# A change to a kernel

A Trainium2 kernel in raw Bass. Each change is traced through the code before it is run; then its result is given, and at the end why.

## The inputs

From the reference program:

~~~python
kernel_name = 'mk_gnn_preln_d2_gnn_r32_00f11a'
~~~

The reference program's inputs, by name, type and shape:

~~~text
x: float32 [3125, 256]
src: int32 [53125]
dst: int32 [53125]
edge_attr_64: float32 [53125, 64]
edge_weight: float32 [53125]
L0_gnn_w1: float32 [64, 256]
L0_gnn_b1: float32 [256]
L0_gnn_w2: float32 [256, 256]
L0_gnn_b2: float32 [256]
L0_gnn_ln_w: float32 [256]
L0_gnn_ln_b: float32 [256]
L0_gnn_wq: float32 [256, 256]
L0_gnn_bq: float32 [256]
L0_gnn_wk: float32 [256, 256]
L0_gnn_bk: float32 [256]
L0_gnn_wv: float32 [256, 256]
L0_gnn_bv: float32 [256]
L0_gnn_wo: float32 [256, 256]
L0_gnn_bo: float32 [256]
L0_gnn_gate: float32 [1]
L1_gnn_W: float32 [256, 256]
L1_gnn_a_l: float32 [1, 4, 64]
L1_gnn_a_r: float32 [1, 4, 64]
~~~

## The kernel

This version passes the check below. Parts that the changes do not touch are left out, as marked.

~~~python
from contextlib import ExitStack
import numpy as np
import concourse.bass as bass
from concourse import mybir
ALU = mybir.AluOpType
ACT = mybir.ActivationFunctionType
AX = mybir.AxisListType
DVE = mybir.EngineType.DVE
PE = mybir.EngineType.PE
ACT_ENGINE = mybir.EngineType.Activation
F32 = mybir.dt.float32
BF16 = mybir.dt.bfloat16
I32 = mybir.dt.int32
P = 128
EPS = 1e-5
BIG = 2.0 ** 100
NEW = 2.0 ** 110
FAR = 2.0 ** 120
SLOPE = 0.2
TINY = 1e-16
AHEAD = 2
class Step:
    def __init__(self, k, u, unroll, total):
        self.k, self.u, self.unroll, self.total = k, u, unroll, total
    def back(self, d):
        return Step(self.k, self.u - d, self.unroll, self.total)
    @property
    def n(self):
        return self.k * self.unroll + self.u
    def real(self):
        return not isinstance(self.k, int) or 0 <= self.n < self.total
    def first(self, count):
        return isinstance(self.k, int) and self.n < count
    def slot(self, ring):
        return self.u % ring
    def turn(self, ring):
        return self.k * (self.unroll // ring) + self.u // ring
def run(eng, total, unroll, lag, body):
    head = min(-(-(lag + max(unroll, 4)) // unroll), total // unroll)
    tail = total // unroll
    def turn(k, steps):
        for u in range(steps):
            body(Step(k, u, unroll, total))
    for k in range(head):
        turn(k, unroll)
    if tail > head:
        with eng.Fori(head, tail) as k:
            turn(k, unroll)
    for k in range(tail, -(-(total + lag) // unroll)):
        turn(k, min(unroll, total + lag - k * unroll))
def gnn_kernel(nc, x, src, dst, edge_attr_64, edge_weight, w1, b1, w2, b2, ln_w, ln_b, wq, bq, wk, bk,
               wv, bv, wo, bo, gate, W, a_l, a_r, out):
    N, H = x.shape
    E, RBF = edge_attr_64.shape
# ... lines 55 to 57 left out
    HE = HD1 + 1
    NT = -(-N // P)
    NLAST = N - (NT - 1) * P
    COLS = 16
    NBLK = -(-E // (P * COLS))
    CC = NBLK * COLS
    REST = E - (NBLK - 1) * P * COLS
    RP, RR = REST // COLS, REST % COLS
    QUADS = CC // 4
    GJ = 2
    GE = GJ * P
    NG = (E + NT * (GE - 1)) // GE
    NG = -(-NG // 4) * 4
    NS = NG * GE
    MINUSED = -(-E // GE)
    REC = H + 4
    KVX = 3 * H
    HR = NH1 * HE
    HP = HR + NH1
    ROW1 = HP + 3 * NH1 // 2
    SKIP = 65536.0
    BG = 4
    NB = NG // BG
    ME = BG + 1
    PARTS = 3 * NH1
    assert NS < SKIP and N < NT * P and QUADS % 8 == 0 and NT % 5 == 0 and NT % 4 == 1
    rec_dram = nc.dram_tensor("sorted_edges", [NS + NT * GE, REC], F32, kind="Internal").ap()
    kvx_dram = nc.dram_tensor("node_kvx", [N, KVX], F32, kind="Internal").ap()
    row1_dram = nc.dram_tensor("node_row1", [N, ROW1], F32, kind="Internal").ap()
    with ExitStack() as ctx:
        def sb(name, shape, dt=F32):
            return ctx.enter_context(nc.sbuf_tensor(name, shape, dt))
        def sem(name):
            return ctx.enter_context(nc.semaphore(name))
# ... lines 92 to 140 left out
        def carve(n):
            v = arena[:, at[0]:at[0] + n]
            at[0] += n
            assert at[0] <= arena_n, at[0]
            return v
# ... lines 146 to 193 left out
        idxB = sb("idxB", [P, 8, GJ], I32)
        srcB = sb("srcB", [P, 8, GJ])
        behind = NT * (H + NH1 * HE)
        oneh = work[:, behind:behind + 8 * GJ * P].rearrange("p (s c n) -> p s c n", s=8, c=GJ)
        behind += 8 * GJ * P
        onehT = work[:, behind:behind + 2 * GJ * P].rearrange("p (s c n) -> p s c n", s=2, c=GJ)
        away = sb("away", [P, 2, GJ, P])
        sc = sb("sc", [P, 2, GJ, NH0])
        smax = sb("smax", [P, 2, GJ])
        pe_ = sb("pe_", [P, 2, GJ, NH0])
        psum_ = sb("psum_", [P, 2, GJ])
        prec = sb("prec", [P, GJ])
        attn = sb("attn", [P, GJ, NH0])
        gmx = sb("gmx", [P, 2, NH1, ME])
        seen = sb("seen", [P, NH1, ME, ME])
        mfw = sb("mfw", [P, NH1, ME])
        zz = sb("zz", [P, BG + 1, NH1])
        hmx = sb("hmx", [P, 2, 2, BG + 1, NH1])
        mdiff = sb("mdiff", [P, 2, NH1])
        mscale = sb("mscale", [P, 2, NH1])
        ez = sb("ez", [P, BG * GJ, NH1])
        el = sb("el", [P, BG * GJ, NH1])
        es = sb("es", [P, BG * GJ, NH1])
        em = sb("em", [P, 2, BG * GJ, NH1])
        ew = sb("ew", [P, 2, BG * GJ, NH1])
        idxC = sb("idxC", [P, 4, BG, GJ], I32)
        srcC = sb("srcC", [P, 4, BG, GJ])
        selcol = sb("selcol", [P, NH1])
        sel = sb("sel", [P, NH1, P], BF16)
        ps = ctx.enter_context(nc.psum_tensor("ps", [P, 8, 512], F32))
        tr = (ps[:, 0, 0:2 * P], ps[:, 7, 0:2 * P])
        trh = (ps[0:PARTS, 0, 2 * P:4 * P], ps[0:PARTS, 7, 2 * P:4 * P])
        S = {}
        def s(name):
            if name not in S:
                S[name] = sem(name)
            return S[name]
        block = ctx.enter_context(nc.Block())
        def alone(eng):
            eng.sem_inc(s("waited_" + ("pool" if eng is nc.gpsimd else "dve")), 1)
        def tiles_of(eng, k, lag, count=8):
            _, values = nc.values_load_multi_w_load_instructions(
                gt_i[0:1, bass.ds(k * 8 + (16 - lag), count)], engines=(eng,), min_val=0, max_val=NT - 1,
                skip_runtime_bounds_check_because="the table's values are bounded by the minimum with NT - 1")
            return values
        def tiles16(eng, k, lag, half):
            _, values = nc.values_load_multi_w_load_instructions(
                gt_i[0:1, bass.ds(k * 16 + (16 - lag + 8 * half), 8)], engines=(eng,), min_val=0, max_val=NT - 1,
                skip_runtime_bounds_check_because="the table's values are bounded by the minimum with NT - 1")
            return values
        def rows_in(r):
            return s(f"kvx_in{r}") if r < 8 else s(f"scattered{r - 8}")
        def rows_base(r):
            return 32 * (NG // 8) if r < 8 else 16 * 4 * (QUADS // 8)
        def batch(st):
            return Step(st.k, st.u // BG, 16 // BG, NB)
        def heads_of(rows, st):
            return rows[:, st.slot(4), :].rearrange("p (h d) -> p h d", d=HE)[:, :, 0:HD1]
        def kvx_g(st):
            r = st.slot(8)
            return kvx_low[:, r, :, :] if r < 4 else kvx_high[:, r - 4, :, :]
        def row_bc(v, n):
            return v.partition_broadcast(P)
        @block.sync
        def _(sp):
            def chunks(w):
                return w.rearrange("(c p) n -> p c n", p=P)
            sp.wait_ge(s("edge_fill"), 3)
            whole = (NBLK - 1) * P * COLS
            for t, v in ((src_i, src), (dst_i, dst), (cut_in, edge_weight)):
                tv = t[:, :].rearrange("p (b j) -> p b j", j=COLS)
                sp.dma_start(tv[:, 0:NBLK - 1, :],
                             v[0:whole].rearrange("(b p j) -> p b j", p=P, j=COLS)).then_inc(s("edges_in"), 16)
                sp.dma_start(tv[0:RP, NBLK - 1, :],
                             v[whole:whole + RP * COLS].rearrange("(p j) -> p j", j=COLS)).then_inc(s("edges_in"), 16)
                sp.dma_start(tv[RP:RP + 1, NBLK - 1, 0:RR],
                             v[whole + RP * COLS:E].rearrange("(p j) -> p j", p=1)).then_inc(s("edges_in"), 16)
            sp.wait_ge(s("x_fill"), 1)
            sp.dma_start(xs[:, 0:NT - 1, :], x[0:(NT - 1) * P, :].rearrange("(t p) n -> p t n", p=P)).then_inc(s("x_in"), 16)
            sp.dma_start(xs[0:NLAST, NT - 1, :], x[(NT - 1) * P:N, :]).then_inc(s("x_in"), 16)
            for i, w in enumerate((wk, wv, wq)):
                sp.dma_start(wqkv[:, :, i * H:(i + 1) * H], chunks(w)).then_inc(s("w_in"), 16)
            for i, v in enumerate((bk, bv, bq)):
                sp.dma_start(bqkv[:, i * H:(i + 1) * H], row_bc(v, H)).then_inc(s("w_in"), 16)
            for t, v in ((b2_bc, b2), (lnw_bc, ln_w), (lnb_bc, ln_b), (bo_bc, bo)):
                sp.dma_start(t[:, :], row_bc(v, H)).then_inc(s("w_in"), 16)
            for t, v in ((al_bc, a_l), (ar_bc, a_r)):
                sp.dma_start(t[:, :], row_bc(v.rearrange("a h d -> (a h d)"), H)).then_inc(s("w_in"), 16)
            for t, w in ((w2_sb, w2), (wo_sb, wo), (W_sb, W)):
                sp.dma_start(t[:, :, :], chunks(w)).then_inc(s("w_in"), 16)
            for half in range(2):
                sp.dma_start(w1_sb[half * RBF:(half + 1) * RBF, :], w1[:, :]).then_inc(s("w_in"), 16)
            with nc.allow_non_contiguous_dma(reason="256 values, once"):
                sp.dma_start(b1_sb[:, :], b1.rearrange("(c p) -> p c", p=P)).then_inc(s("w_in"), 16)
            sp.dma_start(gate_bc[:, :], row_bc(gate, 1)).then_inc(s("w_in"), 16)
            sp.wait_ge(s("const"), 3)
            sp.dma_start(rec_dram[MINUSED * GE:NS, :].rearrange("(g p j) n -> p g (j n)", p=P, j=GJ),
                         zrows[:, :].unsqueeze(1).to_broadcast([P, NG - MINUSED, GJ * REC])).then_inc(s("zeroed"), 16)
            def load_rbf(st):
                if not st.first(2):
                    sp.wait_ge(s("rbf_used"), 4 * st.n - 4)
                sp.dma_start(rbf[:, st.slot(2), :, :],
                             edge_attr_64[bass.ds(st.n * (P * COLS), P * COLS), :].rearrange(
                                 "(p j) n -> p j n", j=COLS)).then_inc(s(f"rbf_in{st.slot(2)}"), 16)
            for i in range(2):
                load_rbf(Step(0, i, 2, NBLK - 1))
            def store_kvx(st):
                i = st.n
                sp.wait_ge(s("xn_ready"), i + 1)
                sp.wait_ge(s("kv_ready"), i + 1)
                rows = NLAST if isinstance(i, int) and i == NT - 1 else P
                sp.dma_start(kvx_dram[bass.ds(i * P, rows), :], kvx_st[0:rows, st.slot(4), :]).then_inc(
                    s(f"kvx_out{st.slot(4)}"), 16)
                g = sp.value_load(zg_i[0:1, bass.ds(i, 1)], min_val=0, max_val=NG + NT - 1)
                sp.dma_start(rec_dram[bass.ds(g * GE, GE), :].rearrange("(p j) n -> p (j n)", j=GJ),
                             zrows[:, :]).then_inc(s("zeroed"), 16)
            sp.wait_ge(s("zg_ready"), 1)
            run(sp, NT, 4, 0, lambda st: store_kvx(st) if st.real() else None)
            for i in range(2, NBLK - 1):
                load_rbf(Step(i // 2, i % 2, 2, NBLK - 1))
            last = (NBLK - 1) % 2
            sp.wait_ge(s("rbf_used"), 4 * (NBLK - 1) - 4)
            sp.dma_start(rbf[0:RP, last, :, :],
                         edge_attr_64[whole:whole + RP * COLS, :].rearrange("(p j) n -> p j n", j=COLS)).then_inc(
                             s(f"rbf_in{last}"), 16)
            sp.dma_start(rbf[RP:RP + 1, last, 0:RR, :],
                         edge_attr_64[whole + RP * COLS:E, :].rearrange("(p j) n -> p j n", p=1)).then_inc(
                             s(f"rbf_in{last}"), 16)
            for r in range(8):
                sp.wait_ge(s(f"scattered{r}"), 16 * 4 * (QUADS // 8))
            def load_rec(st):
                if not st.first(8):
                    sp.wait_ge(s("msgP_ready"), st.n - 7)
                sp.dma_start(recB[:, st.slot(8), :, :].rearrange("p c n -> p (c n)"),
                             rec_dram[bass.ds(st.n * GE, GE), :].rearrange("(p j) n -> p (j n)", j=GJ)).then_inc(
                                 s(f"rec_in{st.slot(8)}"), 16)
            run(sp, NG, 8, 0, load_rec)
            def store_row1(st):
                i = st.n
                sp.wait_ge(s("row1_ready"), i + 1)
                rows = NLAST if isinstance(i, int) and i == NT - 1 else P
                sp.dma_start(row1_dram[bass.ds(i * P, rows), 0:HR], row1[0:rows, st.slot(4), :]).then_inc(
                    s(f"row1_out{st.slot(4)}"), 16)
            run(sp, NT, 4, 0, lambda st: store_row1(st) if st.real() else None)
            sp.wait_ge(s("hr_parts"), 1)
            sp.dma_start(row1_dram[0:(NT - 1) * P, HR:ROW1].rearrange("(t p) n -> p t n", p=P),
                         hrp[:, 0:NT - 1, :]).then_inc(s("hr_out"), 16)
            sp.dma_start(row1_dram[(NT - 1) * P:N, HR:ROW1], hrp[0:NLAST, NT - 1, :]).then_inc(s("hr_out"), 16)
            for i in range(0, NT - 1, 4):
                sp.wait_ge(s("out_ready"), i + 4)
                sp.dma_start(out[i * P:(i + 4) * P, :].rearrange("(t p) n -> p t n", p=P),
                             xs[:, i:i + 4, :]).then_inc(s("out_stored"), 16)
            sp.wait_ge(s("out_ready"), NT)
            sp.dma_start(out[(NT - 1) * P:N, :], xs[0:NLAST, NT - 1, :]).then_inc(s("out_stored"), 16)
            sp.wait_ge(s("out_stored"), 16 * (NT // 4 + 1))
        @block.gpsimd
        def _(pool):
            pool.memset(src_i[:, :], NT * P + P).then_inc(s("edge_fill"), 1)
            pool.memset(dst_i[:, :], 0).then_inc(s("edge_fill"), 1)
            pool.memset(cut_in[:, :], 0.0).then_inc(s("edge_fill"), 1)
            pool.memset(xs[:, NT - 1, :], 0.0).then_inc(s("x_fill"), 1)
            pool.iota(iota1[:, :], [[1, P]], base=1, channel_multiplier=0,
                      allow_small_or_imprecise_dtypes=True).then_inc(s("iota"), 1)
            pool.iota(row_no[:, :], [[0, 1]], base=1, channel_multiplier=1,
                      allow_small_or_imprecise_dtypes=True).then_inc(s("iota"), 1)
            pool.iota(iota_g[:, :], [[1, NG]], base=0, channel_multiplier=0,
                      allow_small_or_imprecise_dtypes=True).then_inc(s("iota"), 1)
            pool.memset(ones[:, :], 1.0).then_inc(s("const"), 1)
            pool.memset(gt_i[:, :], 0).then_inc(s("gt_fill"), 1)
            pool.memset(zrows[:, :], 0.0).then_inc(s("const"), 1)
            pool.memset(meta_in[:, :, :], 0.0).then_inc(s("const"), 1)
            def residual(st):
                i = st.n
                pool.wait_ge(s("h_ready"), i + 1)
                alone(pool)
                pool.tensor_tensor(xs[:, bass.ds(i, 1), :].rearrange("p a n -> p (a n)"),
                                   xs[:, bass.ds(i, 1), :].rearrange("p a n -> p (a n)"),
                                   hq[:, bass.ds(i, 1), :].rearrange("p a n -> p (a n)"), ALU.add).then_inc(
                                       s("xh"), 1)
            run(pool, NT, 5, 0, residual)
            pool.wait_ge(s("w_in"), 16 * 19)
            def affine(st):
                i = st.n
                xn = kvx_st[:, st.slot(4), 2 * H:3 * H]
                pool.wait_ge(s("xn_norm"), i + 1)
                alone(pool)
                pool.tensor_tensor(xn, xn, lnw_bc[:, :], ALU.mult).then_inc(s("xn_w"), 1)
                pool.wait_ge(s("xn_w"), i + 1)
                alone(pool)
                pool.tensor_tensor(xn, xn, lnb_bc[:, :], ALU.add).then_inc(s("xn_ready"), 1)
            run(pool, NT, 4, 0, lambda st: affine(st) if st.real() else None)
            pool.wait_ge(s("pos_ready"), 1)
            pool.memset(acc0[:, :, :], 0.0).then_inc(s("acc0_zero"), 1)
            pool.wait_ge(s("zeroed"), 16 * (NT + 1))
            def scatter(st):
                st = st.back(2)
                if not st.real():
                    return
                pool.wait_ge(s("idxA_ready"), st.n + 1)
                pool.wait_ge(s("rows_cut"), st.n + 1)
                alone(pool)
                for c in range(4):
                    pool.indirect_dma_start(
                        rec_dram[:, :], bass.IndirectOffsetOnAxis(ap=idxA[:, st.slot(8), c:c + 1], axis=0),
                        recA[:, st.slot(8), c, :], None, bounds_check=NS - 1, oob_is_err=False).then_inc(
                            s(f"scattered{st.slot(8)}"), 16)
            run(pool, QUADS, 8, 2, scatter)
            for r in range(4):
                pool.wait_ge(s(f"kvx_out{r}"), 16 * ((NT - r + 3) // 4))
            for r in range(8):
                pool.wait_ge(s(f"scattered{r}"), 16 * 4 * (QUADS // 8))
            def gather0(st):
                pool.wait_ge(s("idxB_ready"), st.n + 1)
                if not st.first(8):
                    pool.wait_ge(s("msgP_ready"), st.n - 7)
                    pool.wait_ge(s("msgA_ready"), st.n - 7)
                alone(pool)
                for j in range(GJ):
                    pool.indirect_dma_start(
                        kvx_g(st)[:, j, :], None, kvx_dram[:, :],
                        bass.IndirectOffsetOnAxis(ap=idxB[:, st.slot(8), j:j + 1], axis=0)).then_inc(
                            s(f"kvx_in{st.slot(8)}"), 16)
            run(pool, NG, 8, 0, gather0)
            pool.wait_ge(s("msgA_ready"), NG)
            pool.wait_ge(s("msgP_ready"), NG)
            pool.memset(acc1[:, :, :], 0.0).then_inc(s("acc1_zero"), 1)
            pool.memset(gmx[:, :, :, 0:1], -BIG).then_inc(s("acc1_zero"), 1)
            pool.memset(hrT[:, :, :], 0.0).then_inc(s("acc1_zero"), 1)
            pool.wait_ge(s("acc0_done"), NG)
            for r in range(4):
                pool.memset(row1[:, r, :].rearrange("p (h d) -> p h d", d=HE)[:, :, HD1:HE], 1.0).then_inc(
                    s("row1_fill"), 1)
            pool.memset(zeros, 0.0).then_inc(s("row1_fill"), 1)
            def products(st):
                i, r = st.n, st.slot(2)
                if not st.first(2):
                    pool.wait_ge(s("hl_ready"), i - 1)
                pool.wait_ge(s("row1_ready"), i + 1)
                alone(pool)
                pool.tensor_tensor(hal[:, r, :].rearrange("p (h d) -> p h d", d=HD1), heads_of(row1, st),
                                   al_bc[:, :].rearrange("p (h d) -> p h d", d=HD1), ALU.mult).then_inc(s("hal"), 1)
            run(pool, NT, 4, 0, lambda st: products(st) if st.real() else None)
            for r in range(4):
                pool.wait_ge(s(f"row1_out{r}"), 16 * ((NT - r + 3) // 4))
            pool.wait_ge(s("hr_out"), 32)
            def gather1(st):
                if not st.real():
                    return
                if st.u % BG == 0:
                    pool.wait_ge(s("idxC_ready"), batch(st).n + 1)
                if not st.first(16):
                    pool.wait_ge(s("msg1_ready"), st.n - 15)
                alone(pool)
                for j in range(GJ):
                    pool.indirect_dma_start(
                        row1_g[:, st.slot(16), j, :], None, row1_dram[:, :],
                        bass.IndirectOffsetOnAxis(ap=idxC[:, batch(st).slot(4), st.u % BG, j:j + 1], axis=0)).then_inc(
                            rows_in(st.slot(16)), 16)
            run(pool, NG, 16, 0, gather1)
        @block.scalar
        def _(act):
            act.wait_ge(s("var"), 1)
            act.activation(rstd[:, :], rstd[:, :], ACT.Sqrt).then_inc(s("std"), 1)
            act.wait_ge(s("nmr"), 1)
            def relu_h(st):
                i = st.n
                act.activation(hq[:, bass.ds(i, 1), :].rearrange("p a n -> p (a n)"),
                               xs[:, bass.ds(i, 1), :].rearrange("p a n -> p (a n)"), ACT.Relu,
                               bias=nmr[:, bass.ds(i, 1)], scale=rstd[:, bass.ds(i, 1)]).then_inc(s("h_ready"), 1)
            run(act, NT, 5, 0, relu_h)
            act.wait_ge(s("var"), 2)
            act.activation(rstd[:, :], rstd[:, :], ACT.Sqrt).then_inc(s("std"), 1)
            act.wait_ge(s("nmr"), 2)
            def node0(st):
                b = st.back(2)
                if b.real():
                    act.wait_ge(s("xn_tr"), b.n + 1)
                    if not b.first(2):
                        act.wait_ge(s("qkv_mm"), b.n - 1)
                    act.copy(xnT[:, b.slot(2), :, :], tr[b.slot(2)].rearrange(
                        "p (c e) -> p c e", c=2)).then_inc(s("xnT"), 1)
                if st.real():
                    i, r = st.n, st.slot(4)
                    if not st.first(4):
                        act.wait_ge(s(f"kvx_out{r}"), 16 * st.turn(4))
                    act.activation(kvx_st[:, r, 2 * H:3 * H], hq[:, bass.ds(i, 1), :].rearrange("p a n -> p (a n)"),
                                   ACT.Identity, bias=nmr[:, bass.ds(i, 1)], scale=rstd[:, bass.ds(i, 1)]).then_inc(
                                       s("xn_norm"), 1)
            run(act, NT, 4, 2, node0)
            act.wait_ge(s("pos_ready"), 1)
            def mlp(st):
                if st.real():
                    if not st.first(8):
                        act.wait_ge(s(f"scattered{st.slot(8)}"), 64 * st.turn(8))
                    act.copy(idxA[:, st.slot(8), :], pos_i[:, bass.ds(st.n * 4, 4)]).then_inc(s("idxA_ready"), 1)
                c = st.back(2)
                st = st.back(1)
                if st.real():
                    act.wait_ge(s("hid_mm"), st.n + 1)
                    if not st.first(2):
                        act.wait_ge(s("row_mm"), 2 * st.n - 2)
                    for m in range(2):
                        bank = 1 + 2 * st.slot(2)
                        act.activation(hidT[:, st.slot(2), m, :, :], ps[:, bank:bank + 2, m * 256:m * 256 + 256],
                                       ACT.Silu, bias=b1_sb[:, m:m + 1]).then_inc(s("hidT"), 1)
                if c.real():
                    act.wait_ge(s("metaA_ready"), c.n + 1)
                    for t in range(2):
                        act.wait_ge(s("recA_ready"), 2 * c.n + t + 1)
                        for i in (2 * t, 2 * t + 1):
                            row = recA[:, c.slot(8), i, :]
                            ins = act.activation(row[:, 0:H], row[:, 0:H], ACT.Copy, scale=row[:, H:H + 1])
                    ins.then_inc(s("rows_cut"), 1)
            run(act, QUADS, 8, 2, mlp)
            def one_hot_away(st, src_ready, away_ready):
                act.wait_ge(src_ready, st.n + 1)
                for j in range(GJ):
                    act.activation(away[:, st.slot(2), j, :], iota1[:, :], ACT.Abs, bias=srcB[:, st.slot(8), j:j + 1],
                                   scale=-1.0).then_inc(away_ready, 1)
            def one_hot_near(st, away_ready, made, used):
                act.wait_ge(away_ready, 2 * st.n + 2)
                if not st.first(8):
                    act.wait_ge(used, st.n - 7)
                act.activation(oneh[:, st.slot(8), :, :], away[:, st.slot(2), :, :], ACT.Relu, bias=1.0,
                               scale=-1.0).then_inc(made, 1)
            def layer0(f):
                if f.real():
                    r8 = f.slot(8)
                    act.wait_ge(s(f"rec_in{r8}"), 16 * f.turn(8) + 16)
                    if not f.first(8):
                        act.wait_ge(s(f"kvx_in{r8}"), 32 * f.turn(8))
                    act.copy(idxB[:, r8, :], recB[:, r8, :, H + 2]).then_inc(s("idxB_ready"), 1)
                    act.copy(srcB[:, r8, :], recB[:, r8, :, H + 1]).then_inc(s("srcB_ready"), 1)
                    act.copy(meta_s[:, bass.ds(f.n, 1), :, :].rearrange("p a c n -> p (a c) n"),
                             recB[:, r8, :, H + 1:H + 3]).then_inc(s("meta_s"), 1)
                st = f.back(AHEAD)
                e = st.back(4)
                if e.real():
                    act.wait_ge(s("sc_ready"), e.n + 1)
                    if not e.first(2):
                        act.wait_ge(s("attn"), e.n - 1)
                    r = e.slot(2)
                    for j in range(GJ):
                        ins = act.activation(pe_[:, r, j, :], sc[:, r, j, :], ACT.Exp, bias=smax[:, r, j:j + 1],
                                             accum_out=psum_[:, r, j:j + 1])
                    ins.then_inc(s("exp0"), 1)
                if st.real():
                    one_hot_away(st, s("srcB_ready"), s("away0"))
                    one_hot_near(st, s("away0"), s("oneh0"), s("agg0_ready"))
                c = st.back(1)
                if c.real():
                    act.wait_ge(s("oneh_tr0"), c.n + 1)
                    if not c.first(2):
                        act.wait_ge(s("qe_ready"), c.n - 1)
                    r = c.slot(2)
                    act.copy(onehT[:, r, :, :], tr[r].rearrange("p (c e) -> p c e", c=GJ)).then_inc(s("onehT0"), 1)
                a = st.back(3)
                if a.real():
                    act.wait_ge(s("qk_sum"), a.n + 1)
                    for j in range(GJ):
                        v = sc[:, a.slot(2), j, :]
                        ins = act.activation(v, v, ACT.Copy, scale=recB[:, a.slot(8), j, H + 3:H + 4])
                    ins.then_inc(s("qk_cut"), 1)
            run(act, NG, 8, 7 + AHEAD, layer0)
            def copy_aT(st):
                act.wait_ge(s("a_tr"), st.n + 1)
                if not st.first(2):
                    act.wait_ge(s("wo_mm"), st.n - 1)
                act.copy(aT[:, st.slot(2), :, :], tr[st.slot(2)].rearrange(
                    "p (c e) -> p c e", c=2)).then_inc(s("aT"), 1)
            run(act, NT, 2, 0, lambda st: copy_aT(st) if st.real() else None)
            act.wait_ge(s("var"), 3)
            act.activation(rstd[:, :], rstd[:, :], ACT.Sqrt).then_inc(s("std"), 1)
            act.wait_ge(s("nmr"), 3)
            def node1(st):
                if st.real():
                    i, r = st.n, st.slot(2)
                    if not st.first(2):
                        act.wait_ge(s("h2_tr"), i - 1)
                    act.activation(h2[:, r, :], xs[:, bass.ds(i, 1), :].rearrange("p a n -> p (a n)"), ACT.Relu,
                                   bias=nmr[:, bass.ds(i, 1)], scale=rstd[:, bass.ds(i, 1)]).then_inc(s("h2"), 1)
                b = st.back(1)
                if b.real():
                    act.wait_ge(s("h2_tr"), b.n + 1)
                    if not b.first(2):
                        act.wait_ge(s("w_mm"), b.n - 1)
                    act.copy(aT[:, b.slot(2), :, :], tr[b.slot(2)].rearrange(
                        "p (c e) -> p c e", c=2)).then_inc(s("h2T"), 1)
                c = st.back(2)
                if c.real():
                    act.wait_ge(s("w_mm"), c.n + 1)
                    if not c.first(4):
                        act.wait_ge(s(f"row1_out{c.slot(4)}"), 16 * c.turn(4))
                        act.wait_ge(s("hl_ready"), c.n - 3)
                    act.copy(heads_of(row1, c), ps[:, 1 + c.slot(2), 0:H].rearrange("p (h d) -> p h d", d=HD1)).then_inc(
                        s("h2c"), 1)
            run(act, NT, 4, 2, node1)
            act.wait_ge(s("meta_s"), NG)
            act.wait_ge(s("row1_ready"), NT)
            act.wait_ge(s("hl_ready"), NT)
            act_tiles = {}
            def indices(f):
                if not f.first(4):
                    act.wait_ge(s("hrT_mm"), BG * f.n - 3 * BG)
                m = meta_s[:, bass.ds(f.n * BG, BG), :, :]
                act.copy(idxC[:, f.slot(4), :, :], m[:, :, :, 1]).then_inc(s("idxC_ready"), 1)
                act.copy(srcC[:, f.slot(4), :, :], m[:, :, :, 0]).then_inc(s("srcC_ready"), 1)
            for i in range(2):
                indices(Step(0, i, 4, NB))
            def layer1(st):
# ... lines 604 to 642 left out
                e = b.back(3)
                if g == 0 and e.real():
                    r = e.slot(2)
                    act.wait_ge(s("em"), e.n + 1)
# ... lines 647 to 655 left out
        def _(dve):
            made = [0]
            def link(ins):
                made[0] += 1
                ins.then_inc(s("chain"), 1)
                dve.wait_ge(s("chain"), made[0])
# ... lines 662 to 670 left out
            def tile(t, i):
                return t[:, bass.ds(i, 1), :].rearrange("p a n -> p (a n)")
            def aggregate(turn):
                dve.wait_ge(s("row_stats"), turn * NT)
                for i in range(NT):
                    ins = dve.bn_aggr(mv[:, i, :], st6[:, i, :])
                link(ins)
            def stats(turn, source, ready):
                def one(st):
                    if ready is not None:
                        dve.wait_ge(ready, st.n + 1)
                    dve.bn_stats(tile(st6, st.n), tile(source, st.n)).then_inc(s("row_stats"), 1)
                run(dve, NT, 5, 0, one)
                aggregate(turn)
            def rstds(n):
                dve.tensor_scalar(rstd[:, :], mv[:, :, 1], EPS, None, ALU.add).then_inc(s("var"), 1)
                dve.wait_ge(s("std"), n)
                link(dve.reciprocal(rstd[:, :], rstd[:, :]))
                dve.scalar_tensor_tensor(nmr[:, :], mv[:, :, 0], -1.0, rstd[:, :], ALU.mult, ALU.mult).then_inc(
                    s("nmr"), 1)
                dve.wait_ge(s("nmr"), n)
# ... lines 692 to 742 left out
            def slots(c):
                part = rank[:, :, bass.ds(c * COLS, COLS)]
                yield dve.tensor_tensor(part, part, off[:, :].unsqueeze(2).to_broadcast([P, NT, COLS]),
                                        ALU.add).then_inc(s("slot_steps"), 1)
                dve.wait_ge(s("slot_steps"), 2 * c + 1)
                yield dve.tensor_tensor(part, part, oh[:, :, bass.ds(c * COLS, COLS)], ALU.mult).then_inc(
                    s("slot_steps"), 1)
                dve.wait_ge(s("slot_steps"), 2 * c + 2)
                yield dve.reduce_sum(pos_f[:, bass.ds(c * COLS, COLS)], part.rearrange("p b c -> p c b"),
                                     axis=AX.X).then_inc(s("slots"), 1)
            def node0(st):
                i, r = st.n, st.slot(2)
                steps = slots(i)
                next(steps)
                dve.wait_ge(s("qkv_mm"), i + 1)
                dve.tensor_tensor(kvx_st[:, st.slot(4), 0:2 * H], ps[:, 1 + r, :], bqkv[:, 0:2 * H],
                                  ALU.add).then_inc(s("kv_ready"), 1)
                next(steps)
                dve.wait_ge(s("xh"), i + 1)
                dve.tensor_tensor(tile(hq, i), ps[:, 3 + r, 0:H], bqkv[:, 2 * H:3 * H], ALU.add).then_inc(
                    s("q_ready"), 1)
                next(steps)
# ... lines 765 to 771 left out
            def mlp(st):
# ... lines 773 to 780 left out
                if st.real():
                    r = st.slot(8)
                    if not st.first(8):
                        dve.wait_ge(s(f"scattered{r}"), 64 * st.turn(8))
                    dve.tensor_copy(recA[:, r, :, H:REC], meta_in[:, bass.ds(st.n * 4, 4), :]).then_inc(
                        s("metaA_ready"), 1)
# ... lines 787 to 799 left out
            def heads(v):
                return v.rearrange("p c (h d) -> p c h d", d=HD0)
            tiles = {}
            def layer0(st):
                a, b, c = st.back(3), st.back(4), st.back(6)
                if a.real():
                    ra, na = a.slot(2), a.n
                    dve.wait_ge(s("qe_ready"), na + 1)
                    dve.wait_ge(s(f"kvx_in{a.slot(8)}"), 32 * a.turn(8) + 32)
                    dve.tensor_tensor(prod[:, :, :], ps[:, 1 + ra, :].rearrange("p (c n) -> p c n", c=GJ),
                                      kvx_g(a)[:, :, 0:H], ALU.mult).then_inc(s("qk"), 1)
# ... lines 811 to 847 left out
            def node1(st):
                if st.real():
                    i = st.n
                    dve.wait_ge(s("wo_mm"), i + 1)
                    dve.tensor_tensor(tile(xs, i), tile(xs, i), ps[:, 1 + st.slot(2), 0:H], ALU.add).then_inc(s("x1"), 1)
                st = st.back(1)
                if st.real():
                    dve.wait_ge(s("x1"), st.n + 1)
                    dve.bn_stats(tile(st6, st.n), tile(xs, st.n)).then_inc(s("row_stats"), 1)
# ... lines 857 to 859 left out
            def node2(st):
# ... lines 861 to 870 left out
                if a.real():
                    dve.wait_ge(s("isnan"), a.n + 1)
                    alone(dve)
                    dve.copy_predicated(row, nan, zeros.rearrange("p (h d) -> p h d", d=HD1)).then_inc(
                        s("row1_ready"), 1)
# ... lines 876 to 932 left out
            def layer1(st):
# ... lines 934 to 960 left out
                e = b.back(1)
                if g == 2 and e.real():
                    q, r = e.slot(4), e.slot(2)
                    hme = ps[:, 6, 0:BG * GJ * 2 * NH1].rearrange("p (c n) -> p c n", n=2 * NH1)
# ... lines 965 to 978 left out
                if m.real():
# ... lines 980 to 984 left out
                    dve.tensor_tensor(msg1[:, m.slot(2), :, :].rearrange("p c (h d) -> p c h d", d=HE),
                                      row1_g[:, m.slot(16), :, 0:HR].rearrange("p c (h d) -> p c h d", d=HE),
                                      ew[:, batch(m).slot(2), GJ * gm:GJ * gm + GJ, :].unsqueeze(3).to_broadcast(
                                          [P, GJ, NH1, HE]), ALU.mult).then_inc(s("msg1_ready"), 1)
                if g == BG - 1 and st.real():
                    top(b, st)
            run(dve, NG, 16, 9, layer1)
# ... lines 992 to 995 left out
            def finish(st):
                i = st.n
                for h in range(NH1):
                    cols = slice(h * HD1, (h + 1) * HD1)
                    ins = dve.scalar_tensor_tensor(tile(xs, i)[:, cols], tile(acc1, i)[:, h * HE:h * HE + HD1],
                                                   tile(den, i)[:, h:h + 1], tile(xs, i)[:, cols], ALU.mult, ALU.add)
                ins.then_inc(s("out_ready"), 1)
            run(dve, NT, 5, 0, finish)
        @block.tensor
        def _(pe):
            def transposes(r, a, b, done):
                pe.transpose(tr[r][:, 0:P], a, ident[:, :])
                pe.transpose(tr[r][:, P:2 * P], b, ident[:, :]).then_inc(done, 1)
# ... lines 1009 to 1036 left out
            def mlp8(k2, u):
                st = Step(k2, u, 8, QUADS)
                q = st
                if q.real():
                    n, r = q.n, q.slot(2)
                    par, qq = u // 4 % 2, u % 4
                    if qq == 0:
                        last = isinstance(k2, int) and n == QUADS - 4
                        pe.wait_ge(s(f"rbf_in{par}"), k2 * 16 + 16 + (16 if last else 0))
                    if not q.first(2):
# ... lines 1047 to 1082 left out
            def one_hot_T(st, made, copied, done):
                n, r, r8 = st.n, st.slot(2), st.slot(8)
                pe.wait_ge(made, n + 1)
                if not st.first(2):
                    pe.wait_ge(copied, n - 1)
                transposes(r, oneh[:, r8, 0, :], oneh[:, r8, 1, :], done)
# ... lines 1089 to 1142 left out
            def h2_of(st):
                return h2[:, st.slot(2), 0:P], h2[:, st.slot(2), P:2 * P]
            def transpose_acc(st):
                i = st.n
                return acc0[:, i, 0:P], acc0[:, i, P:2 * P]
# ... lines 1148 to 1154 left out
            def layer1(st):
                if st.real():
# ... lines 1157 to 1160 left out
                    transposes(r, oneh1[:, r16, 0, :], oneh1[:, r16, 1, :], s("oneh_tr1"))
                    pe.wait_ge(rows_in(r16), rows_base(r16) + 32 * st.turn(16) + 32)
                    for j in range(GJ):
                        ins = pe.matmul(trh[r][:, j * P:(j + 1) * P], row1_g[:, r16, j, HP:ROW1].bitcast(BF16),
# ... lines 1165 to 1168 left out
                if b.real():
# ... lines 1170 to 1181 left out
                    ins.then_inc(s("hr_mm"), 1)
                if b.u % BG in (1, 2) and e.real():
                    pe.wait_ge(s("onehT1"), BG * e.n + BG)
                    pe.wait_ge(s("hm_ready"), e.n + 1)
# ... lines 1186 to 1205 left out
def run8(eng, total, body):
    for u in range(8):
        body(0, u)
    with eng.Fori(1, total // 8 - 1) as k:
        for u in range(8):
            body(k, u)
    for t in range(total // 8 * 8 - 8, total + 2):
        body(t // 8, t % 8)
_INS = ["x", "src", "dst", "edge_attr_64", "edge_weight", "L0_gnn_w1", "L0_gnn_b1", "L0_gnn_w2", "L0_gnn_b2",
        "L0_gnn_ln_w", "L0_gnn_ln_b", "L0_gnn_wq", "L0_gnn_bq", "L0_gnn_wk", "L0_gnn_bk", "L0_gnn_wv",
        "L0_gnn_bv", "L0_gnn_wo", "L0_gnn_bo", "L0_gnn_gate", "L1_gnn_W", "L1_gnn_a_l", "L1_gnn_a_r"]
def kernel(**inputs):
# ... lines 1218 to 1221 left out
    for name in _INS:
        a = np.ascontiguousarray(inputs[name])
        arrays[f"in_{name}"] = a
        args.append(nc.dram_tensor(f"in_{name}", a.shape, mybir.dt.from_np(a.dtype), kind="ExternalInput").ap())
    shape = inputs["x"].shape
    o = nc.dram_tensor("out_0", shape, F32, kind="ExternalOutput").ap()
# ... lines 1228 to 1231 left out
~~~

## The check

Each version is built for the chip and then run in the instruction-level simulator with its race detector on. The run must end, and the outputs must be finite and agree with the reference within bounds. A version can fail by a data race, a semaphore race, a deadlock, NaN or inf, wrong values, a read of memory that it has not written, or a refusal by the build. The simulator fills memory that was never written with NaN and refuses most reads of bytes that still belong to an earlier tile.

## Change 1, to the kernel above

~~~diff
--- before.py
+++ after.py
@@ -391,8 +391,13 @@
                     return
                 pool.wait_ge(s("idxA_ready"), st.n + 1)
                 pool.wait_ge(s("rows_cut"), st.n + 1)
-                alone(pool)
+                before = st.back(1)
                 for c in range(4):
+                    if c >= 2:
+                        pool.wait_ge(s(f"scattered{st.slot(8)}"), 64 * st.turn(8) + 16 * (c - 1))
+                    elif not st.first(1):
+                        pool.wait_ge(s(f"scattered{before.slot(8)}"), 64 * before.turn(8) + 48 + 16 * c)
+                    alone(pool)
                     pool.indirect_dma_start(
                         rec_dram[:, :], bass.IndirectOffsetOnAxis(ap=idxA[:, st.slot(8), c:c + 1], axis=0),
                         recA[:, st.slot(8), c, :], None, bounds_check=NS - 1, oob_is_err=False).then_inc(
~~~

### Trace

1. There is one hunk, inside `scatter` on gpsimd. `alone(pool)` moves from before the `for c in range(4)` loop into it. A new `before = st.back(1)` names the previous quad. For c=2 and c=3 a wait on the quad's own `scattered{slot}` is added. For c=0 and c=1 a wait on the previous quad's semaphore is added, skipped for quad 0. The DMA, `idxA`, `recA`, `rec_dram` and the increment of 16 are unchanged.

2. Index arithmetic. `st` is already `back(2)`, so u runs from -2 to 5 in a full turn. At k=2, u=-2: n=14, slot(8)=6, turn(8)=2+(-1)=1. `before` has u=-3: n=13, slot 5, turn 1. At u=0 and k=2: n=16, slot 0, turn 2; `before` has u=-1, slot 7, turn 1. These name the right semaphores. In the dynamic loop k is a register expression, and `64 * turn + 48` stays affine in it.

3. Can a threshold be unreachable? Each quad adds 4*16=64 to its slot.
 - Quad 0: c=2 waits for 16 and c=3 for 32 on `scattered0`, with two and three DMAs already issued.
 - Quad 1: c=0 waits for `scattered0` >= 48 and c=1 for >= 64; all four DMAs of quad 0 are issued.
 - Quad 8: c=2 waits for `scattered0` >= 80 and c=3 for >= 96, with 64 from quad 0.
 - Last quad, QUADS-1: slot 7, since QUADS % 8 == 0, turn QUADS/8-1, ending at 64*(QUADS/8).

 Every count is issued before its wait, so no cycle arises. `first(1)` skips only n=0, whose predecessor does not exist.

4. `alone(pool)` increments `waited_pool` once per DMA instead of once per quad. No printed line waits on `waited_pool`, so the larger count upsets no printed threshold. It is an ordinary sequencer increment, placed between the wait and the DMA.

5. Which increments can meet the new waits? Take quad 0. c=0 issues, then c=1 issues with no wait between them, since `first(1)` is true. Both carry `.then_inc(s("scattered0"), 16)`. Then c=2 waits for `scattered0` >= 16. The Trainium skill's DMA page states that a software-generated DMA posts its 16 as separate +1s from 16 engines that finish independently, and that two DMAs in flight sharing one semaphore can fill a count for each other. So 16 can be reached by c=0 in full, by c=1 in full, or by 9 from one and 7 from the other. The wait does not identify an increment.

6. Does a queue order on gpsimd close it? The same page says that DMAs through one engine or queue are not ordered at completion, and nothing orders them across the 16 engines. Program order of issue therefore does not fix which DMA supplies the first 16.

7. A middle quad, n=9, slot 1, turn 1. c=0 waits for `scattered0` >= 64*1+48 = 112 with quad 8's c=2 and c=3 both possibly in flight: ambiguous again. c=1 waits for 128, the full total of everything issued on `scattered0`, which is unambiguous. By then n=9's c=0 is in flight on `scattered1`, a different semaphore. c=2 waits for 80 on `scattered1` with c=0 and c=1 of the quad in flight: ambiguous. c=3 waits for 96 with three issued: ambiguous.

8. Compare the older waits on these semaphores. `act.wait_ge(... 64 * st.turn(8))` in `mlp`, the matching dve wait, and the final `16 * 4 * (QUADS // 8)` on sync and gpsimd all ask for the whole count issued on that slot. The next turn's DMAs cannot be issued before `idxA_ready`, which follows the 64*turn wait. Those thresholds therefore need all earlier increments, and they stay sound.

9. Is data harmed? The four DMAs read different `recA[:, slot, c, :]` and `idxA` columns, and nothing new reuses those bytes after the partial waits. `recA` and `idxA` are overwritten only after the full 64. Values should match the unchanged kernel; the extra waits only throttle. The DMA operands are the same, so legality does not change.

10. Weighing: indices, reachability, data and operands all close. What remains is that three of the four waits per quad stop part way through counts shared by DMAs in flight, beginning with quad 0's c=2 at `scattered0` >= 16. This occurs on the first quad on every schedule in which c=0 and c=1 are unordered, and no printed line orders them. The forecast is that the race detector reports a semaphore race there.

Verdict before the run: it fails with a semaphore race (chance of passing: 8 in 100).

### Result

The version failed with a semaphore race.

~~~text
SemaphoreRace: Pool (I-748) waits for semaphore $117 scattered0 >= 16, which can be met by Pool (I-742) (incremented it to 16) and also by Pool (I-746) (incremented it to 32): on hardware the wait may pass after either.
~~~

## Trying a fix

Step 5 found it: I-742 and I-746 are quad 0's c=0 and c=1 DMAs, raising `scattered0` to 16 and 32; I-748 carries c=2's wait for 16. Step 7's other partial waits share the fault. Two in flight need waits for whole issued totals.

~~~diff
--- before.py
+++ after.py
@@ -394,8 +394,8 @@
                 before = st.back(1)
                 for c in range(4):
-                    if c >= 2:
-                        pool.wait_ge(s(f"scattered{st.slot(8)}"), 64 * st.turn(8) + 16 * (c - 1))
-                    elif not st.first(1):
-                        pool.wait_ge(s(f"scattered{before.slot(8)}"), 64 * before.turn(8) + 48 + 16 * c)
+                    if c == 2:
+                        pool.wait_ge(s(f"scattered{st.slot(8)}"), 64 * st.turn(8) + 32)
+                    elif c == 0 and not st.first(1):
+                        pool.wait_ge(s(f"scattered{before.slot(8)}"), 64 * before.turn(8) + 64)
                     alone(pool)
                     pool.indirect_dma_start(
~~~

At c=2 the slot has issued exactly 64 * turn + 32, and at c=0 the previous slot exactly 64 * turn + 64. Each wait needs every increment issued so far; later ones follow it on gpsimd. At most two scatters stay in flight, and every awaited DMA is already issued, so no cycle arises. The older full-count waits keep their thresholds. The remaining risk is a use of `scattered` or `waited_pool` in left-out lines. Chance of passing: 94 in 100.

The patched version passed the check.

The pass confirms that waits for 32 on the quad's own slot and 64 on the previous one are unambiguous; it was not run on a chip. The patch cures the fault and keeps at most two scatters in flight. It gives up the rolling overlap: c=2 now also waits for c=1. "Two in flight need waits for whole issued totals" holds only while the DMAs share a semaphore; separate semaphores could also do.

## Why change 1 failed

The rule comes from the message, and the Trainium skill's DMA page supports it: a wait must not stop part way through a count that several DMAs in flight share.

Before the change, the printed waits on `scattered{r}` for the scatters asked for the whole count of 64 per turn, and the next turn's DMAs stayed behind `idxA_ready`. Step 8 leaves out that `rows_in` reuses these semaphores for the later gathers: the tensor engine's wait in `layer1` asks for the whole scatter count plus 32 per turn, the two gathers of 16 each.

On a chip the faulty waits would only throttle loosely (not run), so only the checker objects.

The trace in hindsight. The forecast was right. Step 5 decided it, and step 6 correctly refused issue order as a defence.

Recounting step 7 gives 112, 128, 80 and 96, as written. Step 10 says "three of the four waits per quad stop part way". That holds from quad 1 on, but quad 0 has only two waits, 16 and 32, and both are partial.

Step 4 rests on printed lines alone for `waited_pool`; the patched version keeps `alone(pool)` once per DMA and passed. The failing result does not test step 9's claim that data is unharmed. The printed full-count waits of 64 support it.

To carry over. When a wait is added among DMAs that share one semaphore, compare each threshold with the total that can have been issued on it before the wait passes. If the threshold is below that total and no earlier wait or explicit drain fixes which DMAs have landed, different increments can meet it.
